# First full version: a two-layer graph-attention kernel in raw engine programs, with the second layer of one four-graph group overlapped with the first layer of the next

A Trainium2 kernel in raw Bass, reviewed for correctness before it was run.

## The reference

~~~python
import numpy as np
import jax
import jax.numpy as jnp
def _softmax(x, axis=-1):
    return jax.nn.softmax(x, axis=axis)
def _gelu(x):
    return jax.nn.gelu(x, approximate=True)
def _silu(x):
    return jax.nn.silu(x)
def _sigmoid(x):
    return jax.nn.sigmoid(x)
def _layernorm(x, axis=-1, eps=1e-05):
    m = jnp.mean(x, axis=axis, keepdims=True)
    v = jnp.var(x, axis=axis, keepdims=True)
    return (x - m) / jnp.sqrt(v + eps)
def _scatter_add(tgt, idx, src, axis=0):
    return tgt.at[idx].add(src)
def _segment_sum(src, seg, n):
    return jax.ops.segment_sum(src, seg, n)
kernel_name = 'mk_adj_seq_d2_adj_r2_57dde2'
def setup_inputs(seed: int=0):
    np.random.seed(seed)
    _w = jnp.asarray
    def _rec_inputs():
        import jax
        import jax.numpy as jnp
        _gk = jax.random.key(seed)
        x = -0.0002928 + 1 * jax.random.normal(jax.random.fold_in(_gk, 1), (128, 128, 256), jnp.float32)
        _w = (1.0 + jnp.arange(128, dtype=jnp.float32)) ** (-0.5)
        _w = _w / _w.mean()
        _pij = jnp.clip(0.125 * _w[:, None] * _w[None, :], 0.0, 1.0)
        _a = jax.random.uniform(jax.random.fold_in(_gk, 2), (128, 128, 128)) < _pij
        adj = _a.astype(jnp.int32)
        return (x, adj)
    x, adj = _rec_inputs()
    def _L0_gnn_setup():
        import jax, jax.numpy as jnp
        import numpy as np
        HIDDEN = 256
        NHEADS = 8
        ALPHA = 0.1
        NUM_HOP = 4
        MASK_VAL = -16384.0
        LN_EPS = 1e-05
        key = jax.random.key(seed)
        ks = jax.random.split(key, 10)
        B, N, H = (8, 512, HIDDEN)
        s = 1.0 / np.sqrt(H)
        x = jax.random.normal(ks[0], (B, N, H), dtype=jnp.float32)
        adj = jax.random.randint(ks[1], (B, N, N), 0, 2, dtype=jnp.int32)
        Wq = jax.random.uniform(ks[2], (H, H), jnp.float32, -s, s)
        bq = jax.random.uniform(ks[3], (H,), jnp.float32, -s, s)
        Wk = jax.random.uniform(ks[4], (H, H), jnp.float32, -s, s)
        bk = jax.random.uniform(ks[5], (H,), jnp.float32, -s, s)
        Wv = jax.random.uniform(ks[6], (H, H), jnp.float32, -s, s)
        bv = jax.random.uniform(ks[7], (H,), jnp.float32, -s, s)
        gamma = jnp.ones((H,), jnp.float32)
        beta = jnp.zeros((H,), jnp.float32)
        return {'x': x, 'adj': adj, 'Wq': Wq, 'bq': bq, 'Wk': Wk, 'bk': bk, 'Wv': Wv, 'bv': bv, 'gamma': gamma, 'beta': beta}
    _L0_gnn_all = _L0_gnn_setup()
    _L0_gnn_in = {k: v for k, v in _L0_gnn_all.items() if k in ('Wq', 'bq', 'Wk', 'bk', 'Wv', 'bv', 'gamma', 'beta')}
    del _L0_gnn_all
    def _L1_gnn_setup():
        import jax, jax.numpy as jnp
        import numpy as np
        B, S, D, H = (2, 1024, 256, 8)
        HD = D // H
        EPS = 1e-05
        def _ln(x, g, b):
            mu = jnp.mean(x, axis=-1, keepdims=True)
            var = jnp.mean((x - mu) ** 2, axis=-1, keepdims=True)
            return (x - mu) * jax.lax.rsqrt(var + EPS) * g + b
        key = jax.random.key(seed)
        ks = jax.random.split(key, 16)
        x = jax.random.normal(ks[0], (B, S, D), dtype=jnp.float32)
        adj = jax.random.randint(ks[1], (B, S, S), 0, 2, dtype=jnp.int32)
        adj = adj.at[:, jnp.arange(S), jnp.arange(S)].set(1)
        edge_attr = jax.random.normal(ks[2], (B, S, S), dtype=jnp.float32)
        sc = 1.0 / np.sqrt(D)
        p = lambda k, shp: jax.random.normal(k, shp, dtype=jnp.float32) * sc
        return {'x': x, 'adj_matrix': adj, 'edge_attr_matrix': edge_attr, 'ln1_g': jnp.ones((D,)), 'ln1_b': jnp.zeros((D,)), 'ln2_g': jnp.ones((D,)), 'ln2_b': jnp.zeros((D,)), 'wq': p(ks[3], (D, D)), 'bq': jnp.zeros((D,)), 'wk': p(ks[4], (D, D)), 'bk': jnp.zeros((D,)), 'wv': p(ks[5], (D, D)), 'bv': jnp.zeros((D,)), 'wo': p(ks[6], (D, D)), 'bo': jnp.zeros((D,)), 'w1': p(ks[7], (D, 4 * D)), 'b1': jnp.zeros((4 * D,)), 'w2': p(ks[8], (4 * D, D)), 'b2': jnp.zeros((D,))}
    _L1_gnn_all = _L1_gnn_setup()
    _L1_gnn_in = {k: v for k, v in _L1_gnn_all.items() if k in ('ln1_g', 'ln1_b', 'ln2_g', 'ln2_b', 'wq', 'bq', 'wk', 'bk', 'wv', 'bv', 'wo', 'bo', 'w1', 'b1', 'w2', 'b2')}
    del _L1_gnn_all
    return {'x': x, 'adj': adj, 'L0_gnn_Wq': _L0_gnn_in['Wq'], 'L0_gnn_bq': _L0_gnn_in['bq'], 'L0_gnn_Wk': _L0_gnn_in['Wk'], 'L0_gnn_bk': _L0_gnn_in['bk'], 'L0_gnn_Wv': _L0_gnn_in['Wv'], 'L0_gnn_bv': _L0_gnn_in['bv'], 'L0_gnn_gamma': _L0_gnn_in['gamma'], 'L0_gnn_beta': _L0_gnn_in['beta'], 'L1_gnn_ln1_g': _L1_gnn_in['ln1_g'], 'L1_gnn_ln1_b': _L1_gnn_in['ln1_b'], 'L1_gnn_ln2_g': _L1_gnn_in['ln2_g'], 'L1_gnn_ln2_b': _L1_gnn_in['ln2_b'], 'L1_gnn_wq': _L1_gnn_in['wq'], 'L1_gnn_bq': _L1_gnn_in['bq'], 'L1_gnn_wk': _L1_gnn_in['wk'], 'L1_gnn_bk': _L1_gnn_in['bk'], 'L1_gnn_wv': _L1_gnn_in['wv'], 'L1_gnn_bv': _L1_gnn_in['bv'], 'L1_gnn_wo': _L1_gnn_in['wo'], 'L1_gnn_bo': _L1_gnn_in['bo'], 'L1_gnn_w1': _L1_gnn_in['w1'], 'L1_gnn_b1': _L1_gnn_in['b1'], 'L1_gnn_w2': _L1_gnn_in['w2'], 'L1_gnn_b2': _L1_gnn_in['b2']}
def reference(x, adj, L0_gnn_Wq, L0_gnn_bq, L0_gnn_Wk, L0_gnn_bk, L0_gnn_Wv, L0_gnn_bv, L0_gnn_gamma, L0_gnn_beta, L1_gnn_ln1_g, L1_gnn_ln1_b, L1_gnn_ln2_g, L1_gnn_ln2_b, L1_gnn_wq, L1_gnn_bq, L1_gnn_wk, L1_gnn_bk, L1_gnn_wv, L1_gnn_bv, L1_gnn_wo, L1_gnn_bo, L1_gnn_w1, L1_gnn_b1, L1_gnn_w2, L1_gnn_b2):
    import jax
    import jax.numpy as jnp
    def _L0_gnn_ref(x, adj, Wq, bq, Wk, bk, Wv, bv, gamma, beta):
        import jax, jax.numpy as jnp
        import numpy as np
        HIDDEN = 256
        NHEADS = 8
        ALPHA = 0.1
        NUM_HOP = 4
        MASK_VAL = -16384.0
        LN_EPS = 1e-05
        B, N, H = x.shape
        u = H // NHEADS
        q = x @ Wq.T + bq
        k = x @ Wk.T + bk
        v = x @ Wv.T + bv
        qh = q.reshape(B, N, NHEADS, u).transpose(0, 2, 1, 3)
        kh = k.reshape(B, N, NHEADS, u).transpose(0, 2, 1, 3)
        vh = v.reshape(B, N, NHEADS, u).transpose(0, 2, 1, 3)
        scores = jnp.einsum('bhnd,bhmd->bhnm', qh, kh)
        mask = (adj == 0)[:, None, :, :]
        scores = jnp.where(mask, MASK_VAL, scores)
        pros = jax.nn.softmax(scores, axis=-1)
        z_init = vh
        z = z_init
        for _ in range(NUM_HOP):
            z = (1.0 - ALPHA) * jnp.einsum('bhnm,bhmd->bhnd', pros, z) + ALPHA * z_init
        h_prime = z.transpose(0, 2, 1, 3).reshape(B, N, H)
        y = x + h_prime
        mu = jnp.mean(y, axis=-1, keepdims=True)
        var = jnp.mean((y - mu) ** 2, axis=-1, keepdims=True)
        return (y - mu) / jnp.sqrt(var + LN_EPS) * gamma + beta
    def _L1_gnn_ref(x, adj_matrix, edge_attr_matrix, ln1_g, ln1_b, ln2_g, ln2_b, wq, bq, wk, bk, wv, bv, wo, bo, w1, b1, w2, b2):
        import jax, jax.numpy as jnp
        import numpy as np
        B, S, D, H = (2, 1024, 256, 8)
        HD = D // H
        EPS = 1e-05
        def _ln(x, g, b):
            mu = jnp.mean(x, axis=-1, keepdims=True)
            var = jnp.mean((x - mu) ** 2, axis=-1, keepdims=True)
            return (x - mu) * jax.lax.rsqrt(var + EPS) * g + b
        b, s, d = x.shape
        residual = x
        nx = _ln(x, ln1_g, ln1_b)
        q = (nx @ wq + bq).reshape(b, s, H, HD).transpose(0, 2, 1, 3)
        k = (nx @ wk + bk).reshape(b, s, H, HD).transpose(0, 2, 1, 3)
        v = (nx @ wv + bv).reshape(b, s, H, HD).transpose(0, 2, 1, 3)
        adjf = adj_matrix.astype(jnp.float32)
        bias = jnp.where(adj_matrix > 0, 0.1 * edge_attr_matrix * adjf, -jnp.inf)[:, None]
        scores = jnp.einsum('bhqd,bhkd->bhqk', q, k) / np.sqrt(HD) + bias
        attn = jax.nn.softmax(scores, axis=-1)
        out = jnp.einsum('bhqk,bhkd->bhqd', attn, v)
        out = out.transpose(0, 2, 1, 3).reshape(b, s, d)
        x1 = residual + (out @ wo + bo)
        n2 = _ln(x1, ln2_g, ln2_b)
        mlp = jax.nn.gelu(n2 @ w1 + b1, approximate=False) @ w2 + b2
        return x1 + mlp
    x = _L0_gnn_ref(x, adj, L0_gnn_Wq, L0_gnn_bq, L0_gnn_Wk, L0_gnn_bk, L0_gnn_Wv, L0_gnn_bv, L0_gnn_gamma, L0_gnn_beta)
    x = _L1_gnn_ref(x, adj, adj, L1_gnn_ln1_g, L1_gnn_ln1_b, L1_gnn_ln2_g, L1_gnn_ln2_b, L1_gnn_wq, L1_gnn_bq, L1_gnn_wk, L1_gnn_bk, L1_gnn_wv, L1_gnn_bv, L1_gnn_wo, L1_gnn_bo, L1_gnn_w1, L1_gnn_b1, L1_gnn_w2, L1_gnn_b2)
    return x
_drawn_inputs = setup_inputs
def setup_inputs(seed=0):
    import zlib
    import numpy as np
    out = dict(_drawn_inputs(seed))
    spreads = {'L0_gnn_gamma': (1.0, 0.2),
     'L0_gnn_beta': (0.0, 0.1),
     'L1_gnn_ln1_g': (1.0, 0.2),
     'L1_gnn_ln1_b': (0.0, 0.1),
     'L1_gnn_ln2_g': (1.0, 0.2),
     'L1_gnn_ln2_b': (0.0, 0.1),
     'L1_gnn_bq': (0.0, 0.267),
     'L1_gnn_bk': (0.0, 0.8),
     'L1_gnn_bv': (0.0, 0.1),
     'L1_gnn_bo': (0.0, 0.1),
     'L1_gnn_b1': (0.0, 0.1),
     'L1_gnn_b2': (0.0, 0.1)}
    factors = {'L0_gnn_bq': 5.774, 'L0_gnn_bk': 8.0}
    for name, (base, spread) in spreads.items():
        noise = np.random.default_rng([zlib.crc32(name.encode()), seed]).standard_normal(out[name].shape)
        drawn = base * np.exp(spread * noise) if base else spread * noise
        out[name] = jnp.asarray(drawn.astype(out[name].dtype))
    for name, factor in factors.items():
        out[name] = (out[name] * factor).astype(out[name].dtype)
    return out
~~~

## The kernel

A first version; none has passed the check yet.

The kernel computes a four-hop graph-attention layer followed by a transformer-style attention and MLP layer over 128 graphs, four graphs at a time, in fp32. One step list drives all engines: a prologue runs layer A of group 0, a runtime loop runs layer A of group j+1 beside layer B of group j, and an epilogue runs the last layer B. Matmul results rotate through four PSUM banks with one full and one free semaphore each, while scores use the other four banks. The LayerNorm gains and shifts of layer B are folded into its weights and biases once at the start.

~~~python
from contextlib import ExitStack
import numpy as np
import concourse.bass as bass
from concourse import mybir
ALU = mybir.AluOpType
ACT = mybir.ActivationFunctionType
F32 = mybir.dt.float32
I32 = mybir.dt.int32
P = 128
H = 256
C = H // P
NH = 8
HD = H // NH
HR = P // HD
FF = 4 * H
FC = FF // P
GB = 4
T = GB * P
RING = 4
HOPS = 4
ALPHA = 0.1
EPS = 1e-5
MASKED = -1e30
LOWEST = -3e38
PE_NS = {"xt": 440, "q": 1716, "k": 1716, "v": 864, "s": 1744, "pt": 436, "hz": 674, "hb": 218,
         "pv": 674, "o": 864, "mt": 440, "w1": 1716, "w2": 3456}
def merge(first, second):
    def paced(steps):
        whole = sum(PE_NS.get(s[0], 0) for s in steps) or 1
        at, out = 0, []
        for n, s in enumerate(steps):
            out.append((at / whole, s))
            at += PE_NS.get(s[0], 0)
        return out
    a, b = paced(first), paced(second)
    out = []
    while a or b:
        out.append((a if not b or (a and a[0][0] <= b[0][0]) else b).pop(0)[1])
    return out
def body_steps():
    project = lambda l: ([("xt", l, c) for c in range(C)] + [(n, l, c) for c in range(C) for n in "qk"]
                         + [("v", l, b) for b in range(GB)])
    pt = lambda l, b: [("pt", l, b, 0), ("pt", l, b, 1)]
    attend_a = [("s", "A", 0), ("s", "A", 1), ("r", "A", 0)]
    for b in range(GB):
        attend_a += pt("A", b)
        if b + 2 < GB:
            attend_a += [("s", "A", b + 2)]
        if b + 1 < GB:
            attend_a += [("r", "A", b + 1)]
    hops, late = [], []
    for k in range(HOPS):
        for b in range(GB):
            hops.append(("hz", "A", b, k))
            late.append(("hb", "A", b, k))
            if len(late) > 1:
                hops.append(late.pop(0))
    hops += late
    attend_b = [("s", "B", 0), ("s", "B", 1), ("r", "B", 0)]
    for b in range(GB):
        attend_b += pt("B", b)
        if b + 2 < GB:
            attend_b += [("s", "B", b + 2)]
        attend_b += [("pv", "B", b)]
        if b + 1 < GB:
            attend_b += [("r", "B", b + 1)]
        if b:
            attend_b += [("o", "B", b - 1)]
        if b > 1:
            attend_b += [("n2", "B", b - 2)]
    attend_b += [("o", "B", GB - 1), ("n2", "B", GB - 2), ("n2", "B", GB - 1)]
    up = [("mt", "B", c) for c in range(C)] + [("w1", "B", f) for f in range(FC)]
    norms = [(n, "A", b) for n in ("n0", "t1", "n1") for b in range(GB)]
    down = [("w2", "B", b) for b in range(GB)]
    return (project("A") + merge(attend_a, project("B")) + merge(hops, attend_b) + [("m0", "A", 0)]
            + up + norms[:GB] + down[:1] + norms[GB:2 * GB] + down[1:2] + norms[2 * GB:] + down[2:])
RING_STEPS = ("xt", "q", "k", "v", "pt", "hz", "hb", "pv", "o", "mt", "w1", "w2")
class Body:
    def __init__(self, layers, ring_before, scores_before, ga, gb):
        self.steps = [s for s in body_steps() if s[1] in layers]
        self.ga, self.gb = ga, gb
        ring = [s for s in self.steps if s[0] in RING_STEPS]
        self.turn = {s: n for n, s in enumerate(ring)}
        self.uses = [len(range(r, len(ring), RING)) for r in range(RING)]
        self.ring_before = ring_before
        self.score_turn = {s[1:]: n for n, s in enumerate(x for x in self.steps if x[0] == "s")}
        self.scores = len(self.score_turn)
        self.scores_before = scores_before
    def bank(self, step):
        return self.turn[step] % RING
    def use(self, step):
        return self.ring_before[self.bank(step)] + (self.turn[step] // RING + 1)
    def score(self, layer, b):
        return self.scores_before + self.score_turn[(layer, b)]
    def half(self, layer, b):
        return self.score_turn[(layer, b)] % 2
def build(nc, x, adj, WqT, bq, WkT, bk, WvT, bv, gamma, beta, ln1_g, ln1_b, ln2_g, ln2_b,
          wq, lbq, wk, lbk, wv, lbv, wo, bo, w1, b1, w2, b2, out):
    G = x.shape[0] // GB
    assert x.shape[1:] == (P, H) and x.shape[0] % GB == 0
    x_v = x.rearrange("(g b) n h -> g n b h", b=GB)
    adj_v = adj.rearrange("(g b) n m -> g n b m", b=GB)
    out_v = out.rearrange("(g b) n h -> g n b h", b=GB)
    with ExitStack() as ctx:
        def sb(name, shape, dt=F32):
            return ctx.enter_context(nc.sbuf_tensor(name, shape, dt))
        def sem(name):
            return ctx.enter_context(nc.semaphore(name))
        wA = {n: sb(f"wA_{n}", [P, C, H]) for n in "qkv"}
        wB = {n: sb(f"wB_{n}", [P, C, H]) for n in "qkv"}
        wo_sb = sb("wo_sb", [P, C, H])
        w1_sb = sb("w1_sb", [P, C, FF])
        w2_sb = sb("w2_sb", [P, FC, H])
        colA = {n: sb(f"colA_{n}", [P, C]) for n in "qk"}
        colB = {n: sb(f"colB_{n}", [P, C]) for n in "qk"}
        b1_col = sb("b1_col", [P, FC])
        g1_col, h1_col = sb("g1_col", [P, C]), sb("h1_col", [P, C])
        g2_col, h2_col = sb("g2_col", [P, C]), sb("h2_col", [P, C])
        h1_wide = sb("h1_wide", [P, C, P])
        bvA_row, bvB_row = sb("bvA_row", [P, H]), sb("bvB_row", [P, H])
        gamma_row, beta_row = sb("gamma_row", [P, H]), sb("beta_row", [P, H])
        bo_row, b2_row = sb("bo_row", [P, H]), sb("b2_row", [P, H])
        ident = sb("ident", [P, P])
        ones = sb("ones", [P, P])
        spare = sb("spare", [P, 1])
        tenth, eps, minus_half = sb("tenth", [P, 1]), sb("eps", [P, 1]), sb("minus_half", [P, 1])
        x_sb = sb("x_sb", [P, GB, H])
        adj_sb = sb("adj_sb", [P, GB, P], I32)
        maskA = sb("maskA", [P, GB, P])
        maskB = sb("maskB", [P, GB, P])
        mask_t = sb("mask_t", [P, GB, P])
        inT = {l: sb(f"inT_{l}", [P, C, T]) for l in "AB"}
        qT = {l: sb(f"qT_{l}", [P, C, T]) for l in "AB"}
        kT = {l: sb(f"kT_{l}", [P, C, T]) for l in "AB"}
        z = {l: sb(f"z_{l}", [P, GB, H]) for l in "AB"}
        cv = sb("cv", [P, GB, H])
        xv = sb("xv", [P, GB, H])
        masked = sb("masked", [P, 2, NH, P])
        probs = sb("probs", [P, 2, NH, P])
        maxes, negmax = sb("maxes", [P, 2, NH]), sb("negmax", [P, 2, NH])
        sums, scaled, rinv = sb("sums", [P, 2, NH]), sb("scaled", [P, 2, NH]), sb("rinv", [P, 2, NH])
        probsT_A = sb("probsT_A", [P, GB, NH, P])
        probsT_B = sb("probsT_B", [P, 2, NH, P])
        zT = sb("zT", [P, GB, C, P])
        oT = sb("oT", [P, 2, C, P])
        y = sb("y", [P, GB, H])
        x1 = sb("x1", [P, GB, H])
        x1b = sb("x1b", [P, GB, H])
        nx = sb("nx", [P, GB, H])
        x2 = sb("x2", [P, GB, H])
        x2b = sb("x2b", [P, GB, H])
        n2 = sb("n2", [P, GB, H])
        mT = sb("mT", [P, C, T])
        hT = sb("hT", [P, FC, T])
        out_sb = sb("out_sb", [P, GB, H])
        stats = {n: sb(f"stats_{n}", [P, GB, 6]) for n in ("n0", "n1", "n2")}
        moments = {n: sb(f"moments_{n}", [P, GB, 2]) for n in ("n0", "n1", "n2")}
        rstd = {n: sb(f"rstd_{n}", [P, GB, 1]) for n in ("n0", "n1", "n2")}
        score_ps = ctx.enter_context(nc.psum_tensor("score_ps", [P, HR, 512], F32))
        ring_ps = ctx.enter_context(nc.psum_tensor("ring_ps", [P, RING, 512], F32))
        s_weights = sem("s_weights")
        s_const0 = sem("s_const0")
        s_const = sem("s_const")
        s_wide = sem("s_wide")
        s_fold = sem("s_fold")
        s_ready = sem("s_ready")
        s_x = sem("s_x")
        s_adj = sem("s_adj")
        s_stored = sem("s_stored")
        s_full = [sem(f"s_full{r}") for r in range(RING)]
        s_free = [sem(f"s_free{r}") for r in range(RING)]
        s_scores = sem("s_scores")
        s_masked = sem("s_masked")
        s_mask = sem("s_mask")
        s_negmax = sem("s_negmax")
        s_exp = sem("s_exp")
        s_scaled = sem("s_scaled")
        s_rinv = sem("s_rinv")
        s_probs = sem("s_probs")
        s_cv = sem("s_cv")
        s_xv = sem("s_xv")
        s_yn = sem("s_yn")
        s_yg = sem("s_yg")
        s_x1 = sem("s_x1")
        s_x1b = sem("s_x1b")
        s_nx = sem("s_nx")
        s_x2b = sem("s_x2b")
        s_n2 = sem("s_n2")
        s_stats = {n: sem(f"s_stats_{n}") for n in ("n0", "n1", "n2")}
        s_moments = {n: sem(f"s_moments_{n}") for n in ("n0", "n1", "n2")}
        s_shifted = {n: sem(f"s_shifted_{n}") for n in ("n0", "n1", "n2")}
        s_rstd = {n: sem(f"s_rstd_{n}") for n in ("n0", "n1", "n2")}
        first = Body("A", [0] * RING, 0, 0, None)
        UA = first.uses
        probe = Body("AB", [0] * RING, 0, None, None)
        UM, SM = probe.uses, probe.scores
        def middle(j):
            return Body("AB", [UA[r] + j * UM[r] for r in range(RING)], j * SM + first.scores, j + 1, j)
        last = Body("B", [UA[r] + (G - 1) * UM[r] for r in range(RING)], (G - 1) * SM + first.scores, None, G - 1)
        def run(eng, steps):
            steps(first)
            with eng.Fori(0, G - 1) as j:
                steps(middle(j))
            steps(last)
        def ring(step, body):
            return ring_ps[:, body.bank(step), :]
        def evacuated(eng, body, step):
            eng.wait_ge(s_free[body.bank(step)], body.use(step))
        block = ctx.enter_context(nc.Block())
        @block.sync
        def _(sp):
            loads = [(wA["q"], WqT), (wA["k"], WkT), (wA["v"], WvT), (wB["q"], wq), (wB["k"], wk), (wB["v"], wv),
                     (wo_sb, wo), (w1_sb, w1), (w2_sb, w2)]
            cols = [(colA["q"], bq), (colA["k"], bk), (colB["q"], lbq), (colB["k"], lbk), (b1_col, b1),
                    (g1_col, ln1_g), (h1_col, ln1_b), (g2_col, ln2_g), (h2_col, ln2_b)]
            rows = [(bvA_row, bv), (bvB_row, lbv), (gamma_row, gamma), (beta_row, beta), (bo_row, bo), (b2_row, b2)]
            sp.dma_start(x_sb[:, :, :], x_v[0]).then_inc(s_x, 16)
            sp.dma_start(adj_sb[:, :, :], adj_v[0]).then_inc(s_adj, 16)
            for t, w in loads:
                sp.dma_start(t[:, :, :], w.rearrange("(c p) n -> p c n", p=P)).then_inc(s_weights, 16)
            for t, v in cols:
                sp.dma_start(t[:, :], v.rearrange("(c p) -> p c", p=P), allow_slow_non_contiguous=True).then_inc(s_weights, 16)
            for t, v in rows:
                sp.dma_start(t[:, :], v.partition_broadcast(P)).then_inc(s_weights, 16)
            def load(g, ga):
                sp.wait_ge(s_xv, GB * (ga + 1))
                sp.dma_start(x_sb[:, :, :], x_v[g]).then_inc(s_x, 16)
                sp.wait_ge(s_mask, 3 * (ga + 1))
                sp.dma_start(adj_sb[:, :, :], adj_v[g]).then_inc(s_adj, 16)
            def store(body):
                for b in range(GB):
                    evacuated(sp, body, ("w2", "B", b))
                    sp.dma_start(out_v[body.gb, :, b, :], out_sb[:, b, :]).then_inc(s_stored, 16)
            load(1, 0)
            with sp.Fori(0, G - 2) as j:
                load(j + 2, j + 1)
                store(middle(j))
            store(middle(G - 2))
            store(last)
            sp.wait_ge(s_stored, 16 * GB * G)
        WEIGHTS = 16 * (9 + 9 + 6)
        FOLDS = 2 * C + FC + 1
        @block.tensor
        def _(pe):
            pe.wait_ge(s_weights, WEIGHTS)
            pe.wait_ge(s_wide, 1)
            for n, (w, h, m) in enumerate([(wB["q"], h1_col, c) for c in range(C)] + [(wB["k"], h1_col, c) for c in range(C)]
                                          + [(w1_sb, h2_col, f) for f in range(FC)]):
                for kc in range(C):
                    last_mm = pe.matmul(ring_ps[:, 0, n:n + 1], w[:, kc, m * P:(m + 1) * P], h[:, kc:kc + 1],
                                        start=(kc == 0), stop=(kc == C - 1))
            for kc in range(C):
                last_mm = pe.matmul(ring_ps[:, 1, 0:H], h1_wide[:, kc, :], wB["v"][:, kc, :],
                                    start=(kc == 0), stop=(kc == C - 1))
            last_mm.then_inc(s_fold, 1)
            pe.wait_ge(s_ready, 1)
            pe.wait_ge(s_const, 1)
            def steps(body):
                def take(step):
                    pe.wait_ge(s_free[body.bank(step)], body.use(step) - 1)
                def done(step, mm):
                    mm.then_inc(s_full[body.bank(step)], 1)
                def xt(step, l, c):
                    if c == 0 and l == "A":
                        pe.wait_ge(s_x, 16 * (body.ga + 1))
                    if c == 0 and l == "B":
                        pe.wait_ge(s_nx, GB * (body.gb + 1))
                    src = x_sb if l == "A" else nx
                    take(step)
                    for b in range(GB):
                        mm = pe.transpose(ring(step, body)[:, b * P:(b + 1) * P], src[:, b, c * P:(c + 1) * P], ident[:, :])
                    done(step, mm)
                def product(step, w, src, m):
                    take(step)
                    for kc in range(C):
                        mm = pe.matmul(ring(step, body), w[:, kc, m * P:(m + 1) * P], src[:, kc, :],
                                       start=(kc == 0), stop=(kc == C - 1))
                    done(step, mm)
                def project(step, l, c):
                    if step[0] == "q" and c == 0:
                        for cc in range(C):
                            evacuated(pe, body, ("xt", l, cc))
                    product(step, (wA if l == "A" else wB)[step[0]], inT[l], c)
                def values(step, l, b):
                    take(step)
                    for kc in range(C):
                        mm = pe.matmul(ring(step, body)[:, 0:H], inT[l][:, kc, b * P:(b + 1) * P],
                                       (wA if l == "A" else wB)["v"][:, kc, :], start=(kc == 0), stop=(kc == C - 1))
                    done(step, mm)
                def scores(step, l, b):
                    if b == 0:
                        evacuated(pe, body, ("k", l, C - 1))
                    pe.wait_ge(s_masked, 2 * body.score(l, b))
                    for h in range(NH):
                        r, c = h % HR, h // HR
                        mm = pe.matmul(score_ps[:, r, c * P:(c + 1) * P],
                                       qT[l][r * HD:(r + 1) * HD, c, b * P:(b + 1) * P],
                                       kT[l][r * HD:(r + 1) * HD, c, b * P:(b + 1) * P], start=True, stop=True)
                    mm.then_inc(s_scores, 1)
                def turn_probs(step, l, b, half):
                    pe.wait_ge(s_probs, 2 * body.score(l, b) + (half + 1))
                    take(step)
                    for r in range(HR):
                        mm = pe.transpose(ring(step, body)[:, r * P:(r + 1) * P],
                                          probs[:, body.half(l, b), half * HR + r, :], ident[:, :])
                    done(step, mm)
                def mix(step, src, prT):
                    take(step)
                    for h in range(NH):
                        r, c = h % HR, h // HR
                        mm = pe.matmul(ring(step, body)[r * HD:(r + 1) * HD, c * P:(c + 1) * P],
                                       src[:, h * HD:(h + 1) * HD], prT[:, h, :], start=True, stop=True)
                    done(step, mm)
                def hop(step, l, b, k):
                    if k == 0:
                        evacuated(pe, body, ("v", l, b))
                        for half in range(2):
                            evacuated(pe, body, ("pt", l, b, half))
                    else:
                        evacuated(pe, body, ("hb", l, b, k - 1))
                    mix(step, z["A"][:, b, :], probsT_A[:, b, :, :])
                def turn_back(step, l, b, k):
                    evacuated(pe, body, ("hz", l, b, k))
                    take(step)
                    for c in range(C):
                        mm = pe.transpose(ring(step, body)[:, c * P:(c + 1) * P], zT[:, b, c, :], ident[:, :])
                    done(step, mm)
                def attend(step, l, b):
                    if b == 0:
                        evacuated(pe, body, ("v", l, GB - 1))
                    for half in range(2):
                        evacuated(pe, body, ("pt", l, b, half))
                    mix(step, z["B"][:, b, :], probsT_B[:, b % 2, :, :])
                def output(step, l, b):
                    evacuated(pe, body, ("pv", l, b))
                    take(step)
                    for kc in range(C):
                        mm = pe.matmul(ring(step, body)[:, 0:H], oT[:, b % 2, kc, :], wo_sb[:, kc, :],
                                       start=(kc == 0), stop=(kc == C - 1))
                    done(step, mm)
                def mt(step, l, c):
                    if c == 0:
                        pe.wait_ge(s_n2, GB * (body.gb + 1))
                    take(step)
                    for b in range(GB):
                        mm = pe.transpose(ring(step, body)[:, b * P:(b + 1) * P], n2[:, b, c * P:(c + 1) * P], ident[:, :])
                    done(step, mm)
                def up(step, l, f):
                    if f == 0:
                        for c in range(C):
                            evacuated(pe, body, ("mt", l, c))
                    product(step, w1_sb, mT, f)
                def down(step, l, b):
                    if b == 0:
                        evacuated(pe, body, ("w1", l, FC - 1))
                    take(step)
                    for f in range(FC):
                        mm = pe.matmul(ring(step, body)[:, 0:H], hT[:, f, b * P:(b + 1) * P], w2_sb[:, f, :],
                                       start=(f == 0), stop=(f == FC - 1))
                    done(step, mm)
                does = {"xt": xt, "q": project, "k": project, "v": values, "s": scores, "pt": turn_probs, "hz": hop,
                        "hb": turn_back, "pv": attend, "o": output, "mt": mt, "w1": up, "w2": down}
                for step in body.steps:
                    if step[0] in does:
                        does[step[0]](step, *step[1:])
            run(pe, steps)
        @block.scalar
        def _(act):
            act.wait_ge(s_weights, WEIGHTS)
            act.wait_ge(s_ready, 1)
            def steps(body):
                def full(step):
                    act.wait_ge(s_full[body.bank(step)], body.use(step))
                def xt(step, l, c):
                    full(step)
                    act.activation(inT[l][:, c, :], ring(step, body), ACT.Copy).then_inc(s_free[body.bank(step)], 1)
                def project(step, l, c):
                    full(step)
                    n = step[0]
                    dst, col = (qT if n == "q" else kT)[l], (colA if l == "A" else colB)[n]
                    scale = HD ** -0.5 if (n, l) == ("q", "B") else 1.0
                    act.activation(dst[:, c, :], ring(step, body), ACT.Identity, bias=col[:, c:c + 1],
                                   scale=scale).then_inc(s_free[body.bank(step)], 1)
                def exps(step, l, b):
                    n, p = body.score(l, b), body.half(l, b)
                    for h in range(NH):
                        if h % HR == 0:
                            act.wait_ge(s_negmax, 2 * n + (h // HR + 1))
                        e = act.activation(probs[:, p, h, :], masked[:, p, h, :], ACT.Exp, bias=negmax[:, p, h:h + 1],
                                           accum_out=sums[:, p, h:h + 1])
                    e.then_inc(s_exp, 1)
                def turn_probs(step, l, b, half):
                    if half == 0:
                        full(step)
                        dst = probsT_A[:, b, 0:HR, :] if l == "A" else probsT_B[:, b % 2, 0:HR, :]
                        act.activation(dst, ring(step, body).rearrange("p (h n) -> p h n", h=HR),
                                       ACT.Copy).then_inc(s_free[body.bank(step)], 1)
                def hop(step, l, b, k):
                    full(step)
                    act.activation(zT[:, b, :, :], ring(step, body)[:, 0:H].rearrange("p (c n) -> p c n", c=C),
                                   ACT.Copy).then_inc(s_free[body.bank(step)], 1)
                def attend(step, l, b):
                    full(step)
                    act.activation(oT[:, b % 2, :, :], ring(step, body)[:, 0:H].rearrange("p (c n) -> p c n", c=C),
                                   ACT.Copy).then_inc(s_free[body.bank(step)], 1)
                def mt(step, l, c):
                    full(step)
                    act.activation(mT[:, c, :], ring(step, body), ACT.Copy).then_inc(s_free[body.bank(step)], 1)
                def up(step, l, f):
                    full(step)
                    act.activation(hT[:, f, :], ring(step, body), ACT.Gelu,
                                   bias=b1_col[:, f:f + 1]).then_inc(s_free[body.bank(step)], 1)
                does = {"xt": xt, "q": project, "k": project, "s": exps, "pt": turn_probs, "hz": hop,
                        "pv": attend, "mt": mt, "w1": up}
                for step in body.steps:
                    if step[0] in does:
                        does[step[0]](step, *step[1:])
            run(act, steps)
        @block.vector
        def _(dve):
            dve.wait_ge(s_weights, WEIGHTS)
            dve.wait_ge(s_const, 1)
            for kc in range(C):
                w = dve.tensor_scalar(h1_wide[:, kc, :], ones[:, :], h1_col[:, kc:kc + 1], None, ALU.mult)
            w.then_inc(s_wide, 1)
            dve.wait_ge(s_fold, 1)
            for n, c in (("q", 0), ("k", C)):
                dve.tensor_tensor(colB[n][:, :], ring_ps[:, 0, c:c + C], colB[n][:, :], ALU.add)
            dve.tensor_tensor(b1_col[:, :], ring_ps[:, 0, 2 * C:2 * C + FC], b1_col[:, :], ALU.add)
            dve.tensor_tensor(bvB_row[:, :], ring_ps[:, 1, 0:H], bvB_row[:, :], ALU.add).then_inc(s_wide, 1)
            dve.wait_ge(s_wide, 2)
            dve.tensor_scalar(colB["q"][:, :], colB["q"][:, :], HD ** -0.5, None, ALU.mult)
            for kc in range(C):
                for n in "qkv":
                    dve.tensor_scalar(wB[n][:, kc, :], wB[n][:, kc, :], g1_col[:, kc:kc + 1], None, ALU.mult)
                w = dve.tensor_scalar(w1_sb[:, kc, :], w1_sb[:, kc, :], g2_col[:, kc:kc + 1], None, ALU.mult)
            w.then_inc(s_ready, 1)
            def steps(body):
                def full(step):
                    dve.wait_ge(s_full[body.bank(step)], body.use(step))
                def wait_apart():
                    dve.memset(spare[:, :], 0.0)
                def mask_a(body):
                    dve.wait_ge(s_adj, 16 * (body.ga + 1))
                    dve.tensor_scalar(maskA[:, :, :], adj_sb[:, :, :], 0.0, MASKED, ALU.is_equal, ALU.mult)\
                       .then_inc(s_mask, 1)
                def mask_b(step, l, _):
                    dve.tensor_scalar(mask_t[:, :, :], adj_sb[:, :, :], 0.0, MASKED, ALU.is_le, ALU.mult)
                    dve.scalar_tensor_tensor(out=maskB[:, :, :], in0=adj_sb[:, :, :], scalar=0.1, in1=adj_sb[:, :, :],
                                             op0=ALU.mult, op1=ALU.mult).then_inc(s_mask, 1)
                    dve.wait_ge(s_mask, 3 * body.ga + 2)
                    dve.tensor_tensor(maskB[:, :, :], mask_t[:, :, :], maskB[:, :, :], ALU.add).then_inc(s_mask, 1)
                def values(step, l, b):
                    full(step)
                    dve.tensor_tensor(z[l][:, b, :], ring(step, body)[:, 0:H], (bvA_row if l == "A" else bvB_row)[:, :],
                                      ALU.add).then_inc(s_free[body.bank(step)], 1)
                def maxima(step, l, b):
                    n, p = body.score(l, b), body.half(l, b)
                    mask = maskA if l == "A" else maskB
                    if b == 0:
                        dve.wait_ge(s_mask, 3 * body.ga + 1 if l == "A" else 3 * (body.gb + 1))
                    dve.wait_ge(s_scores, n + 1)
                    wait_apart()
                    for half in range(2):
                        for r in range(HR):
                            h = half * HR + r
                            t = dve.tensor_tensor_reduce(masked[:, p, h, :], score_ps[:, r, half * P:(half + 1) * P],
                                                         mask[:, b, :], 1.0, LOWEST, ALU.add, ALU.max,
                                                         maxes[:, p, h:h + 1])
                        t.then_inc(s_masked, 1)
                        dve.wait_ge(s_masked, 2 * n + (half + 1))
                        dve.tensor_scalar(negmax[:, p, half * HR:(half + 1) * HR], maxes[:, p, half * HR:(half + 1) * HR],
                                          -1.0, None, ALU.mult).then_inc(s_negmax, 1)
                def reciprocals(step, l, b):
                    n, p = body.score(l, b), body.half(l, b)
                    dve.wait_ge(s_exp, n + 1)
                    if l == "A":
                        dve.tensor_scalar(scaled[:, p, :], sums[:, p, :], 1.0 / (1.0 - ALPHA), None,
                                          ALU.mult).then_inc(s_scaled, 1)
                    else:
                        dve.scalar_tensor_tensor(out=scaled[:, p, :], in0=negmax[:, p, :], scalar=-MASKED / 2,
                                                 in1=sums[:, p, :], op0=ALU.is_lt, op1=ALU.mult).then_inc(s_scaled, 1)
                    dve.wait_ge(s_scaled, n + 1)
                    dve.reciprocal(rinv[:, p, :], scaled[:, p, :]).then_inc(s_rinv, 1)
                def turn_probs(step, l, b, half):
                    if half == 1:
                        full(step)
                        dst = probsT_A[:, b, HR:NH, :] if l == "A" else probsT_B[:, b % 2, HR:NH, :]
                        dve.tensor_copy(dst, ring(step, body).rearrange("p (h n) -> p h n", h=HR))\
                           .then_inc(s_free[body.bank(step)], 1)
                def turn_back(step, l, b, k):
                    full(step)
                    if k == 0:
                        dve.wait_ge(s_cv, GB * body.ga + (b + 1))
                    if k < HOPS - 1:
                        dve.tensor_tensor(z["A"][:, b, :], ring(step, body)[:, 0:H], cv[:, b, :], ALU.add)\
                           .then_inc(s_free[body.bank(step)], 1)
                    else:
                        dve.wait_ge(s_xv, GB * body.ga + (b + 1))
                        dve.tensor_tensor(y[:, b, :], ring(step, body)[:, 0:H], xv[:, b, :], ALU.add)\
                           .then_inc(s_free[body.bank(step)], 1)
                        evacuated(dve, body, step)
                        spread("n0", y, GB * body.ga + b, b)
                def spread(name, src, n, b):
                    dve.bn_stats(stats[name][:, b, :], src[:, b, :]).then_inc(s_stats[name], 1)
                    dve.wait_ge(s_stats[name], n + 1)
                    wait_apart()
                    dve.bn_aggr(moments[name][:, b, :], stats[name][:, b, :]).then_inc(s_moments[name], 1)
                def norm(name, src, dst, n, b, signal):
                    dve.wait_ge(s_rstd[name], n + 1)
                    dve.tensor_scalar(dst[:, b, :], src[:, b, :], moments[name][:, b, 0:1], rstd[name][:, b, :],
                                      ALU.subtract, ALU.mult).then_inc(signal, 1)
                def norm0(step, l, b):
                    norm("n0", y, y, GB * body.ga + b, b, s_yn)
                def spread1(step, l, b):
                    dve.wait_ge(s_x1, GB * body.ga + (b + 1))
                    spread("n1", x1, GB * body.ga + b, b)
                def norm1(step, l, b):
                    norm("n1", x1, nx, GB * body.ga + b, b, s_nx)
                def norm2(step, l, b):
                    norm("n2", x2, n2, GB * body.gb + b, b, s_n2)
                def output(step, l, b):
                    full(step)
                    dve.wait_ge(s_x1b, GB * body.gb + (b + 1))
                    dve.tensor_tensor(x2[:, b, :], ring(step, body)[:, 0:H], x1b[:, b, :], ALU.add)\
                       .then_inc(s_free[body.bank(step)], 1)
                    evacuated(dve, body, step)
                    spread("n2", x2, GB * body.gb + b, b)
                def down(step, l, b):
                    full(step)
                    dve.wait_ge(s_x2b, GB * body.gb + (b + 1))
                    dve.wait_ge(s_stored, 16 * GB * body.gb)
                    dve.tensor_tensor(out_sb[:, b, :], ring(step, body)[:, 0:H], x2b[:, b, :], ALU.add)\
                       .then_inc(s_free[body.bank(step)], 1)
                does = {"v": values, "s": maxima, "r": reciprocals, "pt": turn_probs, "hb": turn_back, "m0": mask_b,
                        "n0": norm0, "t1": spread1, "n1": norm1, "o": output, "n2": norm2, "w2": down}
                if body.ga is not None:
                    mask_a(body)
                for step in body.steps:
                    if step[0] in does:
                        does[step[0]](step, *step[1:])
            run(dve, steps)
        @block.gpsimd
        def _(pool):
            pool.memset(ident[:, :], 0.0)
            pool.memset(ones[:, :], 1.0)
            pool.memset(eps[:, :], EPS)
            pool.memset(minus_half[:, :], -0.5)
            pool.memset(tenth[:, :], ALPHA).then_inc(s_const0, 1)
            pool.wait_ge(s_const0, 1)
            pool.affine_select(out=ident[:, :], in_=ident[:, :], compare_op=ALU.not_equal, fill=1.0, base=0,
                               pattern=[[-1, P]], channel_multiplier=1).then_inc(s_const, 1)
            pool.wait_ge(s_weights, WEIGHTS)
            def steps(body):
                def values(step, l, b):
                    if l == "A":
                        n = GB * body.ga + b
                        evacuated(pool, body, step)
                        pool.tensor_tensor(cv[:, b, :], z["A"][:, b, :], tenth[:, :].to_broadcast([P, H]),
                                           ALU.mult).then_inc(s_cv, 1)
                        pool.wait_ge(s_cv, n + 1)
                        pool.tensor_tensor(xv[:, b, :], x_sb[:, b, :], cv[:, b, :], ALU.add).then_inc(s_xv, 1)
                def normalise(step, l, b):
                    n, p = body.score(l, b), body.half(l, b)
                    pool.wait_ge(s_rinv, n + 1)
                    for half in range(2):
                        hs = slice(half * HR, (half + 1) * HR)
                        pool.tensor_tensor(probs[:, p, hs, :], probs[:, p, hs, :],
                                           rinv[:, p, hs].unsqueeze(2).to_broadcast([P, HR, P]),
                                           ALU.mult).then_inc(s_probs, 1)
                def root(name, n, b):
                    pool.wait_ge(s_moments[name], n + 1)
                    pool.tensor_tensor(rstd[name][:, b, :], moments[name][:, b, 1:2], eps[:, :], ALU.add)\
                        .then_inc(s_shifted[name], 1)
                    pool.wait_ge(s_shifted[name], n + 1)
                    pool.tensor_tensor(rstd[name][:, b, :], rstd[name][:, b, :], minus_half[:, :], ALU.pow)\
                        .then_inc(s_rstd[name], 1)
                def root0(step, l, b, k):
                    if k == HOPS - 1:
                        root("n0", GB * body.ga + b, b)
                def root1(step, l, b):
                    root("n1", GB * body.ga + b, b)
                def scale_shift(step, l, b):
                    n = GB * body.ga + b
                    pool.wait_ge(s_yn, n + 1)
                    pool.tensor_tensor(x1[:, b, :], y[:, b, :], gamma_row[:, :], ALU.mult).then_inc(s_yg, 1)
                    pool.wait_ge(s_yg, n + 1)
                    pool.tensor_tensor(x1[:, b, :], x1[:, b, :], beta_row[:, :], ALU.add).then_inc(s_x1, 1)
                    pool.wait_ge(s_x1, n + 1)
                    if body.gb is not None:
                        evacuated(pool, body, ("o", "B", b))
                    pool.tensor_tensor(x1b[:, b, :], x1[:, b, :], bo_row[:, :], ALU.add).then_inc(s_x1b, 1)
                def residual(step, l, b):
                    root("n2", GB * body.gb + b, b)
                    evacuated(pool, body, step)
                    pool.tensor_tensor(x2b[:, b, :], x2[:, b, :], b2_row[:, :], ALU.add).then_inc(s_x2b, 1)
                does = {"v": values, "r": normalise, "hb": root0, "n0": scale_shift, "t1": root1,
                        "o": residual}
                for step in body.steps:
                    if step[0] in does:
                        does[step[0]](step, *step[1:])
            run(pool, steps)
_INS = ["x", "adj", "L0_gnn_Wq", "L0_gnn_bq", "L0_gnn_Wk", "L0_gnn_bk", "L0_gnn_Wv", "L0_gnn_bv", "L0_gnn_gamma",
        "L0_gnn_beta", "L1_gnn_ln1_g", "L1_gnn_ln1_b", "L1_gnn_ln2_g", "L1_gnn_ln2_b", "L1_gnn_wq", "L1_gnn_bq",
        "L1_gnn_wk", "L1_gnn_bk", "L1_gnn_wv", "L1_gnn_bv", "L1_gnn_wo", "L1_gnn_bo", "L1_gnn_w1", "L1_gnn_b1",
        "L1_gnn_w2", "L1_gnn_b2"]
_TURNED = {"L0_gnn_Wq", "L0_gnn_Wk", "L0_gnn_Wv"}
def kernel(**inputs):
    import numpy as _np
    import concourse.bacc as _bacc
    from concourse import mybir as _mybir
    from concourse.bass_utils import run_bass_kernel_spmd as _run
    nc = _bacc.Bacc("TRN2", target_bir_lowering=False, num_devices=1)
    arrays, args = {}, []
    for name in _INS:
        a = _np.asarray(inputs[name])
        a = _np.ascontiguousarray(a.T if name in _TURNED else a)
        arrays[f"in_{name}_dram"] = a
        args.append(nc.dram_tensor(f"in_{name}_dram", a.shape, _mybir.dt.from_np(a.dtype), kind="ExternalInput").ap())
    shape = tuple(inputs["x"].shape)
    out = nc.dram_tensor("out_0_dram", shape, _mybir.dt.float32, kind="ExternalOutput").ap()
    build(nc, *args, out)
    r = _run(nc, [arrays], core_ids=[0])
    return r.results[0]["out_0_dram"]
~~~

## The check

The check is the build for the chip, then a run in the instruction-level simulator with its race detector on. The run must end, and the outputs must be finite and agree with the reference within bounds. The ways it can end:

A. it passes
B. a data race: two accesses to the same memory (SBUF, PSUM or DRAM) that nothing orders, a PSUM bank conflict among them
C. a semaphore race: a wait that different increments can meet, or an increment or clear that is not ordered with a wait and can change what the wait sees
D. deadlock or hang: instructions wait on each other for ever, whether the build finds the cycle, the simulator stops, or the run times out
E. NaN or inf turns up in an output or on the way
F. wrong values: finite, but they differ from the reference by more than the check allows
G. a read of memory that was never written or still holds another tile's data, or an access out of bounds
H. the build refuses the kernel: no space, an operand or instruction that the hardware rules do not allow, or a check of the builder such as low-precision accumulation
I. the chip stops the program with an error

## The review, before the run

**PSUM ring.** `bank` is `turn % RING`. PE takes a bank at `use - 1` frees, and each ring step has exactly one evacuation. ACT does xt, q, k, pt half 0, hz, pv, mt and w1. DVE does v, pt half 1, hb, o and w2.
- Layer A has 50 ring steps, or 13/13/12/12 per bank. A middle body has 90, or 23/23/22/22.
- `UA[r] + j * UM[r]` carries these counts across trips, although 50 and 90 are not multiples of 4.
- ACT and DVE both increment `s_free[r]`, but PE's take and full lie between any two increments, so they are ordered.

**Score banks.** PE waits `2 * body.score(l, b)` on `s_masked`, so DVE has read both halves of the previous scores. The four row tiles write four different banks. This meets the rule in the Trainium skill's "PSUM — Partial Sum Buffer" that row tiles may not share a bank at once. A second `start=True` in a bank clears bits, not data, and no group is left open.

**Two-slot softmax buffers.** `half` stays aligned because 4 and 8 scores per body are both even.
- `masked`, `negmax` and `sums`: DVE passes r(n-2), which waits on `s_exp`, before maxima(n).
- `probs`: DVE waits full on pt(n-2, half 1) before it signals `s_negmax` for n. ACT therefore cannot overwrite rows PE is still transposing.
- `rinv`: r(n+2) follows that same DVE pt step, which needs `s_probs` at 2n+2.

**Other reuse.**
- `probsT_B` and `oT` (`b % 2`): pv(b-2) precedes pt(b), and o(b-2) precedes pv(b).
- `z["A"]`: the first hb waits on `s_cv`, so Pool has read the initial value.
- `x1b`: Pool waits for `("o", "B", b)` before rewriting it.
- `x2`: DVE's earlier `s_x2b` wait covers Pool's read.
- `x_sb` reloads after `s_xv`, and `adj_sb` after `3 * (ga + 1)` on `s_mask`.
- `out_sb` waits for every earlier store, `16 * GB * body.gb`.

**Same-engine dependences.** DVE and Pool read-after-write pairs carry their own waits, among them `s_masked`, `s_scaled`, `s_stats`, `s_mask`, `s_cv`, `s_yg`, `s_shifted`, and `evacuated(dve, body, step)`.

**Deadlock.** All compute engines follow one step order, and every wait names the same step, an earlier step or a previous body. SP loads group j+2 after layer A's values and `m0` of middle(j), then stores group j. Neither load depends on that store. Loads reach G-1, and the loop covers j = 0..G-2 on the compute engines.

**Setup.** Fold columns 0-1, 2-3 and 4-11 match the DVE slices. Weights are scaled only after `s_fold`. PE enters the steps after `s_ready`, so banks 0 and 1 have been read.

**Space.** The large tensors total about 188 KiB per partition, under the roughly 208 KiB in "SBUF — State Buffer". The two PSUM tensors fill exactly eight banks.

**Numerics.** In layer A, adding -1e30 swallows the score, so an empty row becomes uniform, as with the reference's -16384. `rinv` carries the 0.9, and `cv` and `xv` carry the 0.1 term and the residual. Layer B scales both q and its folded bias by `HD ** -0.5`. `maskB` is 0.1 for an edge and -1e30 otherwise. An empty layer-B row makes `scaled` zero and `rinv` infinite, but the reference is NaN there too. A finite reference therefore excludes that case.

**Uninitialised reads.** Every evacuation reads only columns its matmuls wrote. Score reads stop at column 256, and hz fills all four quadrants.

**Least trust.** Operand and instruction legality cannot be settled by counting. The doubtful forms are `tensor_tensor_reduce` from PSUM with a max accumulator, `ALU.pow` on Pool, matmul operands starting at partition 96, and many waits on loop-derived values. "TensorE: Matmul & The Clock Gate" lists 96 as a legal tile start. The `wait_apart` memset suggests the wait limits of some instructions were considered. No concrete violation was found.

Chances: A 0.63, B 0.08, C 0.02, D 0.04, E 0.04, F 0.05, G 0.02, H 0.11, I 0.01.

Forecast: A

## The result

The version passed the check.

## Why

The build accepted the version, and the simulator with its race detector found nothing. No earlier try and no run with a part left out is shown. Which line is strictly needed is therefore read from the code, and each slip named below is not run.

**Ring counts over the loop.** A layer-A body has 50 ring steps and a middle body 90, neither a multiple of four. `bank` restarts at `turn % RING` in every body, so banks 0 and 1 are used 13 and 23 times, banks 2 and 3 12 and 22 times. `[UA[r] + j * UM[r] for r in range(RING)]` keeps a separate base per bank. One common base would have been wrong for some banks, by one in the first trip of the loop and by one more in each later trip, and a wait would have passed early or never.

**Two engines on one free semaphore.** ACT and DVE both increment `s_free[r]`. PE waits for `body.use(step) - 1` before it refills, and the evacuating engine waits for `s_full` at `use`. Only one evacuation of a bank can be open at a time, so a value names a single step.

**Softmax slots.** A body holds 4 or 8 score steps, so `% 2` agrees with the running order. ACT may write `probs` for score n only after `s_negmax`. DVE gives that after its evacuation of `pt` half 1 for n-2, which PE filled after reading both halves. Issuing `("s", "A", b + 2)` before `pt("A", b)` would have removed this order.

**Input reload.** `sp.wait_ge(s_xv, GB * (ga + 1))` looks like a wait on Pool alone. Pool's `xv` follows DVE's `v` evacuation, which follows PE's `v` matmuls, and those follow the evacuated transposes of `x_sb`. One wait thus covers both readers. `adj_sb` waits for `3 * (ga + 1)`, which includes both reads in `mask_b`. A wait for `3 * ga + 1` would have let the load overwrite data `mask_b` still needs.

**State kept between the layers.** `x1b` made in one body is read by the next body's `o` step. `evacuated(pool, body, ("o", "B", b))` holds the rewrite until DVE has read group `gb`. `maskB` is rewritten at `m0`, after all of `attend_b`, when DVE has waited on `s_masked` for its own last read of it.

**Score banks.** Each row tile `r` writes its own bank in `score_ps[:, r, c * P:(c + 1) * P]`, and PE waits for `2 * body.score(l, b)` on `s_masked`. Heads packed into one bank would have put different row tiles there together.

**Folding.** The bias products use the unscaled weights: DVE scales `wB` and `w1_sb` only after `s_fold`, and PE enters the steps after `s_ready`. Scaling first would have multiplied the LayerNorm shift by the gain. The folded q bias also gets `HD ** -0.5`, matching the `scale` ACT applies to the product.

**Not settled.** `adj` has no forced diagonal, so an empty row is possible in another draw. Layer B would then take the reciprocal of zero, and the reference also has no finite value. The passing run says nothing about that case. It does not show the margin to the error bound either, nor other group counts.

## On a chip

The simulator's agreement leaves open the accuracy of `ACT.Exp`, `ACT.Gelu` and `ALU.pow` on the chip, and whether the real timing of the five engines keeps to the semaphore order as the simulated one did. The code supports the second, since each evacuation carries its own wait and a ring bank is drained by one engine at a time. For the first nothing is shown.

## The review in hindsight

The forecast was right. It rested on several checks, among them counting the ring steps as 50 and 90, splitting them per bank, and checking that PE's take and full lie between any two increments of `s_free[r]`.

Two places were thinner than the conclusion. "`x_sb` reloads after `s_xv`" names the wait but not why PE's transposes are covered too; the chain through the `v` step was needed. The reuse of `y`, `x1`, `nx`, `cv`, `xv`, `mT` and `hT` across bodies was not discussed, though the same step order closes each: for `y`, DVE waits `s_x1` before the next body writes it.

The largest single share of the remaining doubt, 0.11 of 0.37, went to a refusal by the build, chiefly over instruction legality. The run answered that for this build: `tensor_tensor_reduce` from PSUM, `ALU.pow` on Pool and operands at partition 96 were all accepted.

## What to carry to other kernels

When buffers rotate through a loop whose body is not a multiple of the ring size, count the uses per slot and carry a base per slot into the wait values. When one wait guards a buffer with several readers, follow the chain from that wait back to each reader. Where a body leaves data for the next one, find the wait that holds the rewrite until the later body's read.
